# Layer norm, causal grouped-query ALiBi attention, and softmax-gated LoRA feed-forward

A Trainium2 kernel in raw Bass, and a series of changes to it. Each change is traced through the code, then its result is given.

For each batch the kernel normalises `x`, transposes it, runs attention one key/value group at a time over eight 128-row tiles, and ends with a second layer norm and a gated low-rank block. `PREPARE`, `GROUP` and `LAST_GROUP` are lists of plan entries; the tensor, scalar, vector and gpsimd engines each walk the same list through `follow` and execute the entries they have a function for. Every fp32 operand of an attention product is split into a high and a low float32r part: PE first transposes all but the values and the attention output into one of three `turn_ps` banks, ACT writes the high part, DVE writes the low part. Order between engines comes only from semaphores, whose targets are mostly computed from `COUNTS`, the number of increments each phase makes. The buffer `probs` is reused for raw LoRA weights, normalised `x`, and raw keys and values.

## The inputs

The reference program's inputs, by name, type and shape:

~~~text
L0_attn_x: float32 [2, 1024, 512]
L0_attn_Wq: float32 [4096, 512]
L0_attn_Wk: float32 [1024, 512]
L0_attn_Wv: float32 [1024, 512]
L0_attn_Wo: float32 [512, 4096]
L0_attn_q_norm_w: float32 [128]
L0_attn_k_norm_w: float32 [128]
L0_ffn_A: float32 [8, 16, 512]
L0_ffn_B: float32 [8, 512, 16]
L0_ffn_Wr: float32 [8, 512]
L0_ffn_br: float32 [8]
~~~

## The kernel

This version passes the check below.

~~~python
import itertools
import math
from contextlib import ExitStack
import numpy as np
import concourse.bass as bass
from concourse import mybir
ALU = mybir.AluOpType
ACT = mybir.ActivationFunctionType
F32 = mybir.dt.float32
F32R = mybir.dt.float32r
P = 128
LN_EPS = 1e-5
RMS_EPS = 1e-6
NEG_INF = -1e30
LORA_SCALING = 32 / 16
BIG = 3e38
def alibi_slopes(n_heads):
    start = 2 ** (-2 ** (-(math.log2(n_heads) - 3)))
    return np.array([start * start ** i for i in range(n_heads)], dtype=np.float32)
def attention_lora_block(nc, x, Wq, Wk, Wv, Wo, q_norm_w, k_norm_w, A, B, Wr, br, out):
    NB, S, DM = x.shape
    HD = q_norm_w.shape[0]
    H = Wq.shape[0] // HD
    NG = Wk.shape[0] // HD
    G = H // NG
    NE, RK, _ = A.shape
    NT = S // P
    C = DM // P
    W512 = G * HD
    assert HD == P and W512 == 512 and DM == 512 and NE * RK == P and S == 1024
    slopes = alibi_slopes(H)
    CARRIERS = 16
    RING = 3
    LAG = RING - 1
    def q_parts(s):
        return [("q_part", s, c) for c in range(C)] + [("square_q", s), ("inv_q", s)]
    def step(s, following):
        more_q = range(1, NT + 2 if following else NT)
        n = s
        turn = [("turn", "p", s - 1, j) for j in range(n)]
        value = [("values", s - 1, j) for j in range(n)]
        middle = [[turn[j + LAG], value[j]] for j in range(n - LAG)]
        last = value[max(0, n - LAG):]
        m = len(middle)
        cuts = [0, (m + 2) // 3, (2 * m + 2) // 3, m]
        part = [sum(middle[cuts[i]:cuts[i + 1]], []) for i in range(3)]
        weights = [[], [], [], []]
        if s == 0:
            weights = [[("turn", "wo", 0), ("turn", "wo", 1)], [("turn", "wo", 2)], [("turn", "wo", 3)], []]
        if s == NT - 2 and following:
            weights = [[("turn", "wkv", 0)], [("turn", "wkv", 1), ("turn", "wq", 0)], [("turn", "wq", 1), ("turn", "wq", 2)],
                       [("turn", "wq", 3)]]
        plan = [("scores", s, 0)]
        plan += [("y", s - 2)] if s >= 2 else []
        plan += weights[0] + [("exp", s, 0)] + turn[:LAG]
        plan += [("scores", s, 1)]
        plan += ([("norm_q", s + 1)] if s + 1 in more_q else []) + part[0][:2] + [("exp", s, 1)] + weights[1] + part[0][2:]
        plan += [("scores", s, 2), ("invert", s, 0)]
        plan += ([("turn", "q", s + 1)] if s + 1 in more_q else []) + part[1][:2] + weights[2] + [("exp", s, 2)]
        plan += [("normalise", s, 0), ("normalise", s, 1)] + part[1][2:]
        plan += [("scores", s, 3)] + part[2][:2] + weights[3] + [("exp", s, 3)] + part[2][2:]
        q = q_parts(s + 2) if s + 2 in more_q and s + 2 < NT + 2 - (s == NT - 1) else []
        fill = q[:1] if last else []
        for v in last:
            plan += fill + [v]
            q, fill = q[len(fill):], q[len(fill):len(fill) + 1]
        plan += q + [("invert", s, 1), ("normalise", s, 2), ("normalise", s, 3)]
        return plan
    def tail(following):
        n, s = NT, NT - 1
        turn = [("turn", "p", s, j) for j in range(n)]
        value = [("values", s, j) for j in range(n)]
        pair = [[turn[j + LAG], value[j]] for j in range(n - LAG)]
        if not following:
            return [("y", NT - 2)] + turn[:LAG] + sum(pair, []) + value[n - LAG:] + [("y", NT - 1)]
        plan = [("y", NT - 2), ("kv", 0)] + turn[:LAG] + [("kv", 1)] + pair[0] + pair[1] + [("kv", 2)]
        plan += pair[2] + [("kv", 3), ("inv_k",)] + pair[3] + [("table", 0)] + pair[4] + pair[5]
        plan += [("norm_k",), ("turn", "k", 0), value[n - 2], ("turn", "k", 1), value[n - 1], ("split_v",)]
        return plan + q_parts(NT + 1) + [("table", 1), ("y", NT - 1), ("table", 2), ("table", 3)]
    PREPARE = ([("turn", "wkv", i) for i in range(C // 2)] + [("turn", "wq", c) for c in range(C)]
               + [("table", 0)] + [("kv", i) for i in range(NT // 2)] + [("inv_k",)] + q_parts(NT)
               + [("norm_k",), ("turn", "k", 0), ("turn", "k", 1), ("split_v",), ("norm_q", NT), ("turn", "q", NT)]
               + q_parts(NT + 1) + [("table", h) for h in range(1, G)])
    GROUP = sum((step(s, True) for s in range(NT)), []) + tail(True)
    LAST_GROUP = sum((step(s, False) for s in range(NT)), []) + tail(False)
    UNIT_X, UNIT_LOW, n = {}, {}, 0
    for i in range(NT + 3):
        if i < NT:
            UNIT_X[i], n = n, n + 1
        if 0 <= i - 3 < NT:
            UNIT_LOW[i - 3], n = n, n + 1
    def signals(kind):
        return tuple(sum(x[0] == kind for x in plan) for plan in (PREPARE, GROUP, LAST_GROUP))
    q_counts = tuple(sum(x[0] == "q_part" and x[2] == C - 1 for x in plan) for plan in (PREPARE, GROUP, LAST_GROUP))
    COUNTS = {
        "turned": (3, NT, *signals("turn"), 2 * NT),
        "hi_done": (0, NT, *signals("turn"), 0),
        "lo_done": (3, NT, *signals("turn"), 2 * NT),
        "ln_stats": (0, NT, 0, 0, 0, NT), "ln_moments": (0, NT, 0, 0, 0, NT), "ln_var_eps": (0, 2, 0, 0, 0, 2),
        "ln_rstd": (0, 2, 0, 0, 0, 2), "xn_ready": (0, NT, 0, 0, 0, NT),
        "bias_ready": (0, 0, *signals("table"), 0),
        "kv_full": (0, 0, *signals("kv"), 0), "kv_squares": (0, 0, *signals("kv"), 0),
        "kv_copied": (0, 0, *signals("kv"), 0),
        "k_sum_eps": (0, 0, *signals("inv_k"), 0), "k_inv": (0, 0, *signals("inv_k"), 0),
        "k_normed": (0, 0, *signals("norm_k"), 0),
        "v_hi_done": (0, 0, *signals("split_v"), 0), "v_lo_done": (0, 0, *signals("split_v"), 0),
        "q_full": (0, 0, *q_counts, 0), "q_squares": (0, 0, *q_counts, 0), "q_sum_eps": (0, 0, *q_counts, 0),
        "q_inv": (0, 0, *q_counts, 0), "q_normed": (0, 0, *signals("norm_q"), 0),
        "s_full": (0, 0, *signals("scores"), 0), "s_max": (0, 0, *signals("scores"), 0),
        "p_exp": (0, 0, *signals("exp"), 0), "p_inv": (0, 0, *signals("invert"), 0),
        "p_ready": (0, 0, *signals("normalise"), 0),
        "o_full": (0, 0, *signals("y"), 0), "o_hi": (0, 0, *signals("y"), 0), "o_lo": (0, 0, *signals("y"), 0),
        "y_full": (0, 0, *signals("y"), 0), "y_added": (0, 0, *signals("y"), 0),
        "f_full": (0, 0, 0, 0, 0, NT), "f_max": (0, 0, 0, 0, 0, NT), "f_exp": (0, 0, 0, 0, 0, NT),
        "f_inv": (0, 0, 0, 0, 0, NT), "f_gate": (0, 0, 0, 0, 0, NT), "f_low": (0, 0, 0, 0, 0, NT),
        "f_out": (0, 0, 0, 0, 0, NT), "f_added": (0, 0, 0, 0, 0, NT),
    }
    def batch_at(name, b):
        pro, ln, prep, grp, last, ffn = COUNTS[name]
        return b * (ln + prep + (NG - 1) * grp + last + ffn) + pro
    def ln_at(name, b):
        return batch_at(name, b)
    def prepare_at(name, b):
        return batch_at(name, b) + COUNTS[name][1]
    def group_at(name, b, g):
        pro, ln, prep, grp, last, ffn = COUNTS[name]
        return batch_at(name, b) + g * grp + (ln + prep)
    def ffn_at(name, b):
        pro, ln, prep, grp, last, ffn = COUNTS[name]
        return batch_at(name, b) + (ln + prep + (NG - 1) * grp + last)
    def units(plan):
        return {x[1:]: n for n, x in enumerate(x for x in plan if x[0] == "turn")}
    def piece(s, j):
        return s * (s + 1) // 2 + j
    def follow(work, plan):
        for kind, *what in plan:
            if kind in work:
                work[kind](*what)
    with ExitStack() as ctx:
        def sb(name, shape, dt=F32):
            return ctx.enter_context(nc.sbuf_tensor(name, shape, dt))
        def psum(name, shape):
            return ctx.enter_context(nc.psum_tensor(name, shape, F32))
        def sem(name):
            return ctx.enter_context(nc.semaphore(name))
        xnT_hi = sb("xnT_hi", [P, C, S], F32R)
        xnT_lo = sb("xnT_lo", [P, C, S], F32R)
        y = sb("y", [P, NT, DM])
        wqT_hi = sb("wqT_hi", [P, C, W512], F32R)
        wqT_lo = sb("wqT_lo", [P, C, W512], F32R)
        wkvT_hi = sb("wkvT_hi", [P, C, 2 * HD], F32R)
        wkvT_lo = sb("wkvT_lo", [P, C, 2 * HD], F32R)
        woT_hi = sb("woT_hi", [P, G, DM], F32R)
        woT_lo = sb("woT_lo", [P, G, DM], F32R)
        wq_raw = sb("wq_raw", [P, G, DM])
        wkv_raw = sb("wkv_raw", [P, 2, DM])
        wo_raw = sb("wo_raw", [P, C, W512])
        kT_hi = sb("kT_hi", [P, S], F32R)
        kT_lo = sb("kT_lo", [P, S], F32R)
        v_hi = sb("v_hi", [P, NT, HD], F32R)
        v_lo = sb("v_lo", [P, NT, HD], F32R)
        rel = sb("rel", [P, S])
        bias = sb("bias", [P, G, S])
        probs = sb("probs", [P, 2, G, S])
        qn = sb("qn", [P, G, HD])
        qT_hi = sb("qT_hi", [P, 2, G, P], F32R)
        qT_lo = sb("qT_lo", [P, 2, G, P], F32R)
        pT_hi = sb("pT_hi", [P, RING, G * P], F32R)
        pT_lo = sb("pT_lo", [P, RING, G * P], F32R)
        oT_hi = sb("oT_hi", [P, G, P], F32R)
        oT_lo = sb("oT_lo", [P, G, P], F32R)
        arT = sb("arT", [P, C, P + NE])
        bT = sb("bT", [P, DM])
        ident = sb("ident", [P, P])
        slope_row = sb("slope_row", [P, H])
        minus_half = sb("minus_half", [P, NT])
        ln_eps = sb("ln_eps", [P, NT // 2])
        rms_eps = sb("rms_eps", [P, NT])
        scratch = sb("scratch", [P, CARRIERS, 1])
        wq_norm = sb("wq_norm", [P, 1])
        wk_norm = sb("wk_norm", [P, 1])
        wk_scaled = sb("wk_scaled", [P, 1])
        br_row = sb("br_row", [P, NE])
        stats = sb("stats", [P, NT, 6])
        moments = sb("moments", [P, NT, 2])
        var_eps = sb("var_eps", [P, NT])
        rstd = sb("rstd", [P, NT])
        k_sum = sb("k_sum", [P, NT])
        k_sum_eps_t = sb("k_sum_eps_t", [P, NT])
        k_inv_t = sb("k_inv_t", [P, NT])
        q_sum = sb("q_sum", [P, G])
        q_sum_eps_t = sb("q_sum_eps_t", [P, G])
        q_inv_t = sb("q_inv_t", [P, G])
        neg_max = sb("neg_max", [P, 2, G])
        p_sum = sb("p_sum", [P, 2, G])
        p_inv_t = sb("p_inv_t", [P, 2, G])
        f_neg_max = sb("f_neg_max", [P, NT])
        f_sum = sb("f_sum", [P, NT])
        f_inv_t = sb("f_inv_t", [P, NT])
        slots = probs[:].rearrange("p a h s -> p (a h) s")
        kv_raw = probs[:, 0, 0:2, :].rearrange("p a (t d) -> p (a t) d", d=2 * HD)
        k_norm = probs[:, 0, 2, :].rearrange("p (t d) -> p t d", d=HD)
        x_normed = slots[:, :, 0:DM]
        x_turned = slots[:, :, DM:2 * DM]
        low_gated = bias[:, 0, :].rearrange("p (t n) -> p t n", n=P)
        low_turned = bias[:, 1, :].rearrange("p (t n) -> p t n", n=P)
        a_raw = slots[:, 0, 0:DM]
        wr_raw = slots[0:NE, 1, 0:DM]
        b_raw = slots[:, 2, 0:DM].rearrange("p (o h r) -> p o h r", o=C, r=RK)
        f_logits, f_weights, f_gates = (
            bias[:, 2, i * NT * NE:(i + 1) * NT * NE].rearrange("p (t n) -> p t n", n=NE) for i in range(3))
        s_ps = psum("s_ps", [P, 1024])
        turn_ps = [psum(f"turn_ps{i}", [P, 512]) for i in range(RING)]
        q_ps = psum("q_ps", [P, 512])
        o_ps = psum("o_ps", [P, 512])
        y_ps = psum("y_ps", [P, 512])
        sems = {name: sem(name) for name in COUNTS}
        ident_ready = sem("ident_ready")
        rel_ready = sem("rel_ready")
        tables_ready = sem("tables_ready")
        wk_scaled_ready = sem("wk_scaled_ready")
        pool_step = sem("pool_step")
        small_loaded = sem("small_loaded")
        ffn_loaded = sem("ffn_loaded")
        x_loaded = [sem(f"x_loaded{i}") for i in range(NT // 2)]
        wkv_loaded = sem("wkv_loaded")
        wq_loaded = sem("wq_loaded")
        wo_loaded = sem("wo_loaded")
        stored = sem("stored")
        block = ctx.enter_context(nc.Block())
        def run_plans(engine, run, b, with_group=False):
            def prepared(name):
                return prepare_at(name, b) + (COUNTS[name][2] - COUNTS[name][3])
            run(PREPARE, prepared, lambda name: prepare_at(name, b), *([0] if with_group else []))
            with engine.Fori(0, NG - 1) as g:
                run(GROUP, lambda name: group_at(name, b, g), lambda name: group_at(name, b, g),
                    *([g + 1] if with_group else []))
            run(LAST_GROUP, lambda name: group_at(name, b, NG - 1), lambda name: group_at(name, b, NG - 1),
                *([NG - 1] if with_group else []))
        @block.sync
        def _(sp):
            x_v = x.rearrange("b (t p) d -> b p t d", p=P)
            out_v = out.rearrange("b (t p) d -> b p t d", p=P)
            wq_v = Wq.rearrange("(g h p) d -> g p h d", h=G, p=P)
            wk_v = Wk.rearrange("(g p) d -> g p d", p=P)
            wv_v = Wv.rearrange("(g p) d -> g p d", p=P)
            wo_v = Wo.rearrange("(c p) (g n) -> g p c n", p=P, n=W512)
            def load_wqkv(g):
                sp.dma_start(wkv_raw[:, 0, :], wk_v[g]).then_inc(wkv_loaded, 16)
                sp.dma_start(wkv_raw[:, 1, :], wv_v[g]).then_inc(wkv_loaded, 16)
                sp.dma_start(wq_raw[:], wq_v[g]).then_inc(wq_loaded, 16)
            def load_wo(g):
                sp.dma_start(wo_raw[:], wo_v[g]).then_inc(wo_loaded, 16)
            wo_turned = units(GROUP)["wo", G - 1] + 1
            def load_next(b, g, following):
                sp.wait_ge(sems["turned"], group_at("turned", b, g))
                load_wqkv(following)
                sp.wait_ge(sems["turned"], group_at("turned", b, g) + wo_turned)
                load_wo(following)
            def load_x(b):
                for i in range(NT // 2):
                    sp.dma_start(y[:, 2 * i:2 * i + 2, :], x_v[b, :, 2 * i:2 * i + 2, :]).then_inc(x_loaded[i], 16)
            def store(b):
                for t in range(NT):
                    sp.wait_ge(sems["f_added"], ffn_at("f_added", b) + t + 1)
                    sp.dma_start(out_v[b, :, t, :], y[:, t, :]).then_inc(stored, 16)
            load_x(0)
            load_wqkv(0)
            load_wo(0)
            for b in range(NB):
                with sp.Fori(0, NG - 1) as g:
                    load_next(b, g, g + 1)
                if b < NB - 1:
                    load_next(b, NG - 1, 0)
                store(b)
                sp.wait_ge(stored, 16 * NT * (b + 1))
                if b < NB - 1:
                    load_x(b + 1)
        @block.scalar
        def _(act):
            act.dma_start(a_raw, A.rearrange("h r d -> (h r) d")).then_inc(ffn_loaded, 16)
            act.dma_start(wr_raw, Wr).then_inc(ffn_loaded, 16)
            for o in range(C):
                act.dma_start(b_raw[:, o], B.rearrange("h (o p) r -> o p h r", p=P)[o]).then_inc(ffn_loaded, 16)
            act.dma_start(wq_norm[:], q_norm_w.rearrange("(p a) -> p a", a=1)).then_inc(small_loaded, 16)
            act.dma_start(wk_norm[:], k_norm_w.rearrange("(p a) -> p a", a=1)).then_inc(small_loaded, 16)
            act.dma_start(br_row[:], br.rearrange("(a n) -> a n", a=1).broadcast_to((P, NE))).then_inc(small_loaded, 16)
            act.wait_ge(small_loaded, 48)
            act.wait_ge(wk_scaled_ready, 1)
            def high(base, unit, target, source, scale=None):
                act.wait_ge(sems["turned"], base + unit + 1)
                if scale is None:
                    nc.scalar.activation(target, source, ACT.Copy).then_inc(sems["hi_done"], 1)
                else:
                    nc.scalar.activation(target, source, ACT.Copy, scale=scale).then_inc(sems["hi_done"], 1)
            with act.Fori(0, NB) as b:
                base = ln_at("turned", b)
                for t in range(NT):
                    high(base, t, xnT_hi[:, :, t * P:(t + 1) * P],
                         turn_ps[t % RING][:].rearrange("p (c n) -> p c n", c=C))
                def run(plan, at, start):
                    unit_of = units(plan)
                    base = start("turned")
                    def turn(what, *which):
                        unit = unit_of[(what, *which)]
                        bank = turn_ps[unit % RING][:]
                        if what == "p":
                            high(base, unit, pT_hi[:, piece(*which) % RING, :], bank)
                        elif what == "q":
                            high(base, unit, qT_hi[:, which[0] % 2].rearrange("p h n -> p (h n)"), bank, wq_norm[:])
                        elif what == "k":
                            high(base, unit, kT_hi[:, which[0] * 512:(which[0] + 1) * 512], bank, wk_scaled[:])
                        elif what == "wkv":
                            i = which[0]
                            high(base, unit, wkvT_hi[:, 2 * i:2 * i + 2, :].rearrange("p c n -> p (c n)"), bank)
                        elif what == "wq":
                            high(base, unit, wqT_hi[:, which[0], :], bank)
                        elif what == "wo":
                            high(base, unit, woT_hi[:, which[0], :], bank)
                    def exp(s, h):
                        n = s * G + h
                        L = (s + 1) * P
                        act.wait_ge(sems["s_max"], at("s_max") + n + 1)
                        row = probs[:, s % 2, h, 0:L]
                        nc.scalar.activation(row, row, ACT.Exp, bias=neg_max[:, s % 2, h:h + 1], scale=-1.0,
                                             accum_out=p_sum[:, s % 2, h:h + 1]).then_inc(sems["p_exp"], 1)
                    def square_q(s):
                        act.wait_ge(sems["q_full"], at("q_full") + s - 1)
                        for h in range(G):
                            last = nc.scalar.activation(qn[:, h, :], q_ps[:, h * HD:(h + 1) * HD], ACT.Square,
                                                        accum_out=q_sum[:, h:h + 1])
                        last.then_inc(sems["q_squares"], 1)
                    def kv(i):
                        act.wait_ge(sems["kv_full"], start("kv_full") + i + 1)
                        for t in range(2):
                            last = nc.scalar.activation(k_norm[:, 2 * i + t, :], s_ps[:, 512 * (i % 2) + t * 2 * HD:][:, 0:HD],
                                                        ACT.Square, accum_out=k_sum[:, 2 * i + t:2 * i + t + 1])
                        last.then_inc(sems["kv_squares"], 1)
                    def split_v():
                        act.wait_ge(sems["kv_copied"], start("kv_copied") + NT // 2)
                        if plan is GROUP:
                            act.wait_ge(sems["o_full"], at("o_full") + NT)
                        nc.scalar.activation(v_hi[:], kv_raw[:, :, HD:2 * HD], ACT.Copy).then_inc(sems["v_hi_done"], 1)
                    def values(s, j):
                        if j == s:
                            act.wait_ge(sems["o_full"], at("o_full") + s + 1)
                            nc.scalar.activation(oT_hi[:].rearrange("p h n -> p (h n)"), o_ps[:],
                                                 ACT.Copy).then_inc(sems["o_hi"], 1)
                    follow({"turn": turn, "exp": exp, "square_q": square_q, "kv": kv, "split_v": split_v,
                            "values": values}, plan)
                run_plans(act, run, b)
                for t in range(NT):
                    act.wait_ge(sems["f_max"], ffn_at("f_max", b) + t + 1)
                    nc.scalar.activation(f_weights[:, t, :], f_logits[:, t, :], ACT.Exp, bias=f_neg_max[:, t:t + 1],
                                         scale=-1.0, accum_out=f_sum[:, t:t + 1]).then_inc(sems["f_exp"], 1)
        @block.gpsimd
        def _(pool):
            nc.gpsimd.memset(ident[:], 0.0).then_inc(pool_step, 1)
            nc.gpsimd.iota(rel[:], [[1, S]], base=-(S - P), channel_multiplier=-1,
                           allow_small_or_imprecise_dtypes=True).then_inc(pool_step, 1)
            pool.wait_ge(pool_step, 2)
            nc.gpsimd.affine_select(out=ident[:], in_=ident[:], compare_op=ALU.not_equal, fill=1.0, base=0,
                                    pattern=[[-1, P]], channel_multiplier=1).then_inc(ident_ready, 1)
            nc.gpsimd.affine_select(out=rel[:], in_=rel[:], compare_op=ALU.is_ge, fill=NEG_INF, base=S - P,
                                    pattern=[[-1, S]], channel_multiplier=1).then_inc(rel_ready, 1)
            pool.wait_ge(rel_ready, 1)
            pool.wait_ge(tables_ready, 1)
            def inverse_root(base_eps, target, eps_t, source, eps, n, name_eps, name_out):
                nc.gpsimd.tensor_tensor(eps_t, source, eps, ALU.add).then_inc(sems[name_eps], 1)
                pool.wait_ge(sems[name_eps], base_eps + 1)
                nc.gpsimd.tensor_tensor(target, eps_t, minus_half[:, 0:n], ALU.pow).then_inc(sems[name_out], 1)
            def layer_norm(at):
                half = NT // 2
                for i in range(2):
                    r = slice(i * half, (i + 1) * half)
                    pool.wait_ge(sems["ln_moments"], at("ln_moments") + half * (i + 1))
                    inverse_root(at("ln_var_eps") + i, rstd[:, r], var_eps[:, r], moments[:, r, 1], ln_eps[:], half,
                                 "ln_var_eps", "ln_rstd")
            with pool.Fori(0, NB) as b:
                layer_norm(lambda name: ln_at(name, b))
                def run(plan, at, start, g):
                    def inv_q(s):
                        n = at("q_sum_eps") + s - 2
                        pool.wait_ge(sems["q_squares"], at("q_squares") + s - 1)
                        inverse_root(n, q_inv_t[:], q_sum_eps_t[:], q_sum[:], rms_eps[:, 0:G], G, "q_sum_eps", "q_inv")
                    def inv_k():
                        pool.wait_ge(sems["kv_squares"], start("kv_squares") + NT // 2)
                        inverse_root(start("k_sum_eps"), k_inv_t[:], k_sum_eps_t[:], k_sum[:], rms_eps[:], NT,
                                     "k_sum_eps", "k_inv")
                    def normalise(s, h):
                        L = (s + 1) * P
                        if h % 2 == 0:
                            pool.wait_ge(sems["p_inv"], at("p_inv") + 2 * s + h // 2 + 1)
                        row = probs[:, s % 2, h, 0:L]
                        nc.gpsimd.tensor_tensor(row, row, p_inv_t[:, s % 2, h:h + 1].to_broadcast((P, L)),
                                                ALU.mult).then_inc(sems["p_ready"], 1)
                    def table(h):
                        if h == 0:
                            pool.wait_ge(sems["turned"], start("turned") + 1)
                        if plan is GROUP:
                            pool.wait_ge(sems["s_max"], at("s_max") + (NT - 1) * G + h + 1)
                        nc.gpsimd.tensor_tensor(bias[:, h, :], rel[:],
                                                slope_row[:, bass.ds(g * G + h, 1)].to_broadcast((P, S)),
                                                ALU.mult).then_inc(sems["bias_ready"], 1)
                    follow({"inv_q": inv_q, "inv_k": inv_k, "normalise": normalise, "table": table}, plan)
                run_plans(pool, run, b, True)
                layer_norm(lambda name: ffn_at(name, b))
        @block.vector
        def _(dve):
            nc.vector.memset(minus_half[:], -0.5)
            nc.vector.memset(ln_eps[:], LN_EPS)
            nc.vector.memset(rms_eps[:], HD * RMS_EPS)
            for h in range(H):
                last = nc.vector.memset(slope_row[:, h:h + 1], float(slopes[h]))
            last.then_inc(tables_ready, 1)
            dve.wait_ge(small_loaded, 48)
            carriers = itertools.count()
            def alone():
                nc.vector.memset(scratch[:, next(carriers) % CARRIERS, :], 0.0)
            nc.vector.tensor_scalar(wk_scaled[:], wk_norm[:], math.sqrt(HD), None, ALU.mult).then_inc(wk_scaled_ready, 1)
            dve.wait_ge(wk_scaled_ready, 1)
            dve.wait_ge(sems["turned"], 1)
            nc.vector.tensor_copy(arT[:, :, 0:P], turn_ps[0][:].rearrange("p (c n) -> p c n", c=C)).then_inc(sems["lo_done"], 1)
            dve.wait_ge(sems["turned"], 2)
            nc.vector.tensor_copy(arT[:, :, P:P + NE], turn_ps[1][:, 0:C * NE].rearrange("p (c n) -> p c n", c=C)).then_inc(sems["lo_done"], 1)
            dve.wait_ge(sems["turned"], 3)
            nc.vector.tensor_copy(bT[:], turn_ps[2][:]).then_inc(sems["lo_done"], 1)
            def layer_norm(at, ready):
                half = NT // 2
                for i in range(2):
                    for t in range(i * half, (i + 1) * half):
                        ready(t)
                        nc.vector.bn_stats(stats[:, t, :], y[:, t, :]).then_inc(sems["ln_stats"], 1)
                    for t in range(i * half, (i + 1) * half):
                        dve.wait_ge(sems["ln_stats"], at("ln_stats") + t + 1)
                        alone()
                        nc.vector.bn_aggr(moments[:, t, :], stats[:, t, :]).then_inc(sems["ln_moments"], 1)
                for t in range(NT):
                    if t % half == 0:
                        dve.wait_ge(sems["ln_rstd"], at("ln_rstd") + t // half + 1)
                    nc.vector.tensor_scalar(x_normed[:, t, :], y[:, t, :], moments[:, t, 0:1], rstd[:, t:t + 1],
                                            ALU.subtract, ALU.mult).then_inc(sems["xn_ready"], 1)
            def low(base, unit, target, source, high, scale=None):
                dve.wait_ge(sems["hi_done"], base + unit + 1)
                if scale is None:
                    nc.vector.tensor_tensor(target, source, high.bitcast(F32), ALU.subtract).then_inc(sems["lo_done"], 1)
                else:
                    nc.vector.scalar_tensor_tensor(target, source, scale, high.bitcast(F32), ALU.mult,
                                                   ALU.subtract).then_inc(sems["lo_done"], 1)
            with dve.Fori(0, NB) as b:
                def x_ready(t):
                    if t % 2 == 0:
                        dve.wait_ge(x_loaded[t // 2], b * 16 + 16)
                layer_norm(lambda name: ln_at(name, b), x_ready)
                base = ln_at("hi_done", b)
                for t in range(NT):
                    cols = slice(t * P, (t + 1) * P)
                    low(base, t, xnT_lo[:, :, cols], turn_ps[t % RING][:].rearrange("p (c n) -> p c n", c=C),
                        xnT_hi[:, :, cols])
                def run(plan, at, start):
                    unit_of = units(plan)
                    base = start("hi_done")
                    def turn(what, *which):
                        unit = unit_of[(what, *which)]
                        bank = turn_ps[unit % RING][:]
                        if what == "p":
                            r = piece(*which) % RING
                            low(base, unit, pT_lo[:, r, :], bank, pT_hi[:, r, :])
                        elif what == "q":
                            flat = "p h n -> p (h n)"
                            low(base, unit, qT_lo[:, which[0] % 2].rearrange(flat), bank, qT_hi[:, which[0] % 2].rearrange(flat),
                                wq_norm[:])
                        elif what == "k":
                            cols = slice(which[0] * 512, (which[0] + 1) * 512)
                            low(base, unit, kT_lo[:, cols], bank, kT_hi[:, cols], wk_scaled[:])
                        elif what == "wkv":
                            chunks = slice(2 * which[0], 2 * which[0] + 2)
                            low(base, unit, wkvT_lo[:, chunks, :].rearrange("p c n -> p (c n)"), bank,
                                wkvT_hi[:, chunks, :].rearrange("p c n -> p (c n)"))
                        elif what == "wq":
                            low(base, unit, wqT_lo[:, which[0], :], bank, wqT_hi[:, which[0], :])
                        elif what == "wo":
                            low(base, unit, woT_lo[:, which[0], :], bank, woT_hi[:, which[0], :])
                    def scores(s, h):
                        n = s * G + h
                        L = (s + 1) * P
                        if s == 0:
                            dve.wait_ge(sems["bias_ready"], at("bias_ready") - G + h + 1)
                        dve.wait_ge(sems["s_full"], at("s_full") + n + 1)
                        alone()
                        at_col = 512 * (h % 2) if L <= 512 else 0
                        nc.vector.tensor_tensor_reduce(
                            out=probs[:, s % 2, h, 0:L], in0=s_ps[:, at_col:at_col + L], in1=bias[:, h, S - L:S],
                            scale=-1.0, scalar=BIG, op0=ALU.add, op1=ALU.min,
                            accum_out=neg_max[:, s % 2, h:h + 1]).then_inc(sems["s_max"], 1)
                    def invert(s, i):
                        n = s * G + 2 * i + 1
                        dve.wait_ge(sems["p_exp"], at("p_exp") + n + 1)
                        nc.vector.reciprocal(p_inv_t[:, s % 2, 2 * i:2 * i + 2],
                                             p_sum[:, s % 2, 2 * i:2 * i + 2]).then_inc(sems["p_inv"], 1)
                    def norm_q(s):
                        dve.wait_ge(sems["q_inv"], at("q_inv") + s - 1)
                        nc.vector.tensor_tensor(qn[:], q_ps[:].rearrange("p (h d) -> p h d", h=G),
                                                q_inv_t[:].unsqueeze(2).to_broadcast((P, G, HD)),
                                                ALU.mult).then_inc(sems["q_normed"], 1)
                    def kv(i):
                        dve.wait_ge(sems["kv_squares"], start("kv_squares") + i + 1)
                        nc.vector.tensor_copy(kv_raw[:, 2 * i:2 * i + 2, :],
                                              s_ps[:, 512 * (i % 2):512 * (i % 2 + 1)].rearrange("p (t n) -> p t n", t=2))\
                            .then_inc(sems["kv_copied"], 1)
                    def norm_k():
                        dve.wait_ge(sems["kv_copied"], start("kv_copied") + NT // 2)
                        dve.wait_ge(sems["k_inv"], start("k_inv") + 1)
                        nc.vector.tensor_tensor(k_norm[:], kv_raw[:, :, 0:HD],
                                                k_inv_t[:].unsqueeze(2).to_broadcast((P, NT, HD)),
                                                ALU.mult).then_inc(sems["k_normed"], 1)
                    def split_v():
                        dve.wait_ge(sems["v_hi_done"], start("v_hi_done") + 1)
                        nc.vector.tensor_tensor(v_lo[:], kv_raw[:, :, HD:2 * HD], v_hi[:].bitcast(F32),
                                                ALU.subtract).then_inc(sems["v_lo_done"], 1)
                    def values(s, j):
                        if j == s:
                            dve.wait_ge(sems["o_hi"], at("o_hi") + s + 1)
                            nc.vector.tensor_tensor(oT_lo[:].rearrange("p h n -> p (h n)"), o_ps[:],
                                                    oT_hi[:].rearrange("p h n -> p (h n)").bitcast(F32),
                                                    ALU.subtract).then_inc(sems["o_lo"], 1)
                    def add_y(s):
                        dve.wait_ge(sems["y_full"], at("y_full") + s + 1)
                        nc.vector.tensor_tensor(y[:, s, :], y_ps[:], y[:, s, :], ALU.add).then_inc(sems["y_added"], 1)
                    follow({"turn": turn, "scores": scores, "invert": invert, "norm_q": norm_q, "kv": kv, "norm_k": norm_k,
                            "split_v": split_v, "values": values, "y": add_y}, plan)
                run_plans(dve, run, b)
                def fat(name):
                    return ffn_at(name, b)
                def y_ready(t):
                    if t == 0:
                        dve.wait_ge(sems["y_added"], fat("y_added"))
                layer_norm(fat, y_ready)
                for i in range(NT + 4):
                    if i < NT:
                        dve.wait_ge(sems["turned"], fat("turned") + UNIT_X[i] + 1)
                        nc.vector.tensor_copy(x_turned[:, i, :], turn_ps[UNIT_X[i] % RING][:]).then_inc(sems["lo_done"], 1)
                    if 0 <= i - 1 < NT:
                        t = i - 1
                        dve.wait_ge(sems["f_full"], fat("f_full") + t + 1)
                        alone()
                        nc.vector.tensor_tensor_reduce(
                            out=f_logits[:, t, :], in0=(q_ps, o_ps)[t % 2][:, P:P + NE], in1=br_row[:], scale=-1.0,
                            scalar=BIG, op0=ALU.add, op1=ALU.min, accum_out=f_neg_max[:, t:t + 1]).then_inc(sems["f_max"], 1)
                    if 0 <= i - 2 < NT:
                        t = i - 2
                        dve.wait_ge(sems["f_exp"], fat("f_exp") + t + 1)
                        nc.vector.reciprocal(f_inv_t[:, t:t + 1], f_sum[:, t:t + 1]).then_inc(sems["f_inv"], 1)
                        dve.wait_ge(sems["f_inv"], fat("f_inv") + t + 1)
                        nc.vector.tensor_scalar(f_gates[:, t, :], f_weights[:, t, :], f_inv_t[:, t:t + 1],
                                                NE * LORA_SCALING, ALU.mult, ALU.mult).then_inc(sems["f_gate"], 1)
                        dve.wait_ge(sems["f_gate"], fat("f_gate") + t + 1)
                        nc.vector.tensor_tensor(low_gated[:, t, :].rearrange("p (h r) -> p h r", r=RK),
                                                (q_ps, o_ps)[t % 2][:, 0:P].rearrange("p (h r) -> p h r", r=RK),
                                                f_gates[:, t, :].unsqueeze(2).to_broadcast((P, NE, RK)),
                                                ALU.mult).then_inc(sems["f_low"], 1)
                    if 0 <= i - 3 < NT:
                        t = i - 3
                        dve.wait_ge(sems["turned"], fat("turned") + UNIT_LOW[t] + 1)
                        nc.vector.tensor_copy(low_turned[:, t, :], turn_ps[UNIT_LOW[t] % RING][:, 0:P]).then_inc(sems["lo_done"], 1)
                    if 0 <= i - 4 < NT:
                        t = i - 4
                        dve.wait_ge(sems["f_out"], fat("f_out") + t + 1)
                        nc.vector.tensor_tensor(y[:, t, :], y_ps[:], y[:, t, :], ALU.add).then_inc(sems["f_added"], 1)
        @block.tensor
        def _(pe):
            def turn(base, unit, sources, start_free=None):
                if base is not None:
                    pe.wait_ge(sems["lo_done"], base + max(0, unit - RING + 1))
                width = sources[0].shape[0]
                for i, source in enumerate(sources):
                    last = nc.tensor.transpose(turn_ps[unit % RING][0:source.shape[1], i * width:(i + 1) * width],
                                               source, ident[0:width, 0:width])
                last.then_inc(sems["turned"], 1)
            def split_product(target, pairs, start=True, stop=True):
                for i, ((a_hi, a_lo), (b_hi, b_lo)) in enumerate(pairs):
                    for k, (a, m) in enumerate(((a_hi, b_hi), (a_hi, b_lo), (a_lo, b_hi))):
                        last = nc.tensor.matmul(target, a, m, start=start and i == 0 and k == 0,
                                                stop=stop and i == len(pairs) - 1 and k == 2)
                return last
            pe.wait_ge(ident_ready, 1)
            pe.wait_ge(ffn_loaded, 16 * (2 + C))
            turn(None, 0, [a_raw[:, c * P:(c + 1) * P] for c in range(C)])
            turn(None, 1, [wr_raw[:, c * P:(c + 1) * P] for c in range(C)])
            turn(None, 2, [b_raw[:, o].rearrange("p h r -> p (h r)") for o in range(C)])
            with pe.Fori(0, NB) as b:
                base = ln_at("lo_done", b)
                for t in range(NT):
                    pe.wait_ge(sems["xn_ready"], ln_at("xn_ready", b) + t + 1)
                    turn(base, t, [x_normed[:, t, c * P:(c + 1) * P] for c in range(C)])
                def run(plan, at, start, g):
                    unit_of = units(plan)
                    base = start("lo_done")
                    ready = b * NG + g + 1
                    def turn_what(what, *which):
                        unit = unit_of[(what, *which)]
                        if what == "p":
                            s, j = which
                            if j == 0:
                                pe.wait_ge(sems["p_ready"], at("p_ready") + (s + 1) * G)
                            sources = [probs[:, s % 2, h, j * P:(j + 1) * P] for h in range(G)]
                        elif what == "q":
                            pe.wait_ge(sems["q_normed"], at("q_normed") + which[0])
                            sources = [qn[:, h, :] for h in range(G)]
                        elif what == "k":
                            if which[0] == 0:
                                pe.wait_ge(sems["k_normed"], start("k_normed") + 1)
                            sources = [k_norm[:, t, :] for t in range(4 * which[0], 4 * which[0] + 4)]
                        elif what == "wkv":
                            if which[0] == 0:
                                pe.wait_ge(wkv_loaded, 32 * ready)
                            sources = [wkv_raw[:, m, c * P:(c + 1) * P]
                                       for c in (2 * which[0], 2 * which[0] + 1) for m in range(2)]
                        elif what == "wq":
                            if which[0] == 0:
                                pe.wait_ge(wq_loaded, 16 * ready)
                            sources = [wq_raw[:, h, which[0] * P:(which[0] + 1) * P] for h in range(G)]
                        elif what == "wo":
                            if which[0] == 0:
                                pe.wait_ge(wo_loaded, 16 * (ready if plan is LAST_GROUP else ready - 1))
                            sources = [wo_raw[:, c, which[0] * P:(which[0] + 1) * P] for c in range(C)]
                        turn(base, unit, sources)
                    def q_part(s, c):
                        if c == 0:
                            if plan is PREPARE and s == NT:
                                pe.wait_ge(sems["lo_done"], base + unit_of["wq", C - 1] + 1)
                            elif plan is GROUP and s == NT:
                                pe.wait_ge(sems["lo_done"], base + unit_of["wq", C - 1] + 1)
                            if not (plan is PREPARE and s == NT):
                                pe.wait_ge(sems["q_normed"], at("q_normed") + s - 1)
                        tok = slice(s % NT * P, (s % NT + 1) * P)
                        last = split_product(q_ps[:], [((xnT_hi[:, c, tok], xnT_lo[:, c, tok]), (wqT_hi[:, c, :], wqT_lo[:, c, :]))],
                                             start=c == 0, stop=c == C - 1)
                        if c == C - 1:
                            last.then_inc(sems["q_full"], 1)
                    def scores(s, h):
                        L = (s + 1) * P
                        n = s * G + h
                        if h == 0 and s == 0:
                            pe.wait_ge(sems["lo_done"], base)
                        elif h == 0:
                            pe.wait_ge(sems["lo_done"], base + unit_of["q", s] + 1)
                        if L > 512:
                            pe.wait_ge(sems["s_max"], at("s_max") + n)
                        elif n >= 2:
                            pe.wait_ge(sems["s_max"], at("s_max") + n - 1)
                        for c in range(0, L, 512):
                            w = min(512, L - c)
                            at_col = 512 * (h % 2) if L <= 512 else c
                            last = split_product(s_ps[:, at_col:at_col + w],
                                                 [((qT_hi[:, s % 2, h, :], qT_lo[:, s % 2, h, :]),
                                                   (kT_hi[:, c:c + w], kT_lo[:, c:c + w]))])
                        last.then_inc(sems["s_full"], 1)
                    def kv(i):
                        if i == 0 and plan is PREPARE:
                            pe.wait_ge(sems["lo_done"], base + unit_of["wkv", C // 2 - 1] + 1)
                        elif i == 0:
                            pe.wait_ge(sems["s_max"], at("s_max") + NT * G)
                        if i >= 2:
                            pe.wait_ge(sems["kv_copied"], start("kv_copied") + i - 1)
                        for t in range(2):
                            tok = slice((2 * i + t) * P, (2 * i + t + 1) * P)
                            col = 512 * (i % 2) + t * 2 * HD
                            last = split_product(s_ps[:, col:col + 2 * HD],
                                                 [((xnT_hi[:, c, tok], xnT_lo[:, c, tok]), (wkvT_hi[:, c, :], wkvT_lo[:, c, :]))
                                                  for c in range(C)])
                        last.then_inc(sems["kv_full"], 1)
                    def values(s, j):
                        if s == 0:
                            pe.wait_ge(sems["v_lo_done"], at("v_lo_done"))
                        r = piece(s, j) % RING
                        pe.wait_ge(sems["lo_done"], base + unit_of["p", s, j] + 1)
                        last = split_product(o_ps[:], [((v_hi[:, j, :], v_lo[:, j, :]), (pT_hi[:, r, :], pT_lo[:, r, :]))],
                                             start=j == 0, stop=j == s)
                        if j == s:
                            last.then_inc(sems["o_full"], 1)
                    def y_product(s):
                        pe.wait_ge(sems["o_lo"], at("o_lo") + s + 1)
                        if s == 0:
                            pe.wait_ge(sems["lo_done"], base + unit_of["wo", G - 1] + 1)
                        else:
                            pe.wait_ge(sems["y_added"], at("y_added") + s)
                        split_product(y_ps[:], [((oT_hi[:, h, :], oT_lo[:, h, :]), (woT_hi[:, h, :], woT_lo[:, h, :]))
                                                for h in range(G)]).then_inc(sems["y_full"], 1)
                    follow({"turn": turn_what, "q_part": q_part, "scores": scores, "kv": kv, "values": values,
                            "y": y_product}, plan)
                run_plans(pe, run, b, True)
                def fat(name):
                    return ffn_at(name, b)
                for i in range(NT + 4):
                    if i < NT:
                        pe.wait_ge(sems["xn_ready"], fat("xn_ready") + i + 1)
                        turn(fat("lo_done"), UNIT_X[i], [x_normed[:, i, c * P:(c + 1) * P] for c in range(C)])
                    if 0 <= i - 1 < NT:
                        t = i - 1
                        pe.wait_ge(sems["lo_done"], fat("lo_done") + UNIT_X[t] + 1)
                        if t >= 2:
                            pe.wait_ge(sems["f_low"], fat("f_low") + t - 1)
                        for c in range(C):
                            last = nc.tensor.matmul((q_ps, o_ps)[t % 2][:, 0:P + NE], x_turned[:, t, c * P:(c + 1) * P],
                                                    arT[:, c, :], start=c == 0, stop=c == C - 1)
                        last.then_inc(sems["f_full"], 1)
                    if 0 <= i - 3 < NT:
                        t = i - 3
                        pe.wait_ge(sems["f_low"], fat("f_low") + t + 1)
                        turn(fat("lo_done"), UNIT_LOW[t], [low_gated[:, t, :]])
                    if 0 <= i - 4 < NT:
                        t = i - 4
                        pe.wait_ge(sems["lo_done"], fat("lo_done") + UNIT_LOW[t] + 1)
                        if t:
                            pe.wait_ge(sems["f_added"], fat("f_added") + t)
                        nc.tensor.matmul(y_ps[:], low_turned[:, t, :], bT[:], start=True, stop=True).then_inc(sems["f_out"], 1)
_INS = ["L0_attn_x", "L0_attn_Wq", "L0_attn_Wk", "L0_attn_Wv", "L0_attn_Wo", "L0_attn_q_norm_w", "L0_attn_k_norm_w",
        "L0_ffn_A", "L0_ffn_B", "L0_ffn_Wr", "L0_ffn_br"]
def kernel(**inputs):
    import concourse.bacc as bacc
    from concourse.bass_utils import run_bass_kernel_spmd
    nc = bacc.Bacc("TRN2", target_bir_lowering=False, num_devices=1)
    arrays, args = {}, []
    for name in _INS:
        a = np.ascontiguousarray(inputs[name])
        arrays[f"in_{name}"] = a
        args.append(nc.dram_tensor(f"in_{name}", a.shape, mybir.dt.from_np(a.dtype), kind="ExternalInput").ap())
    shape = inputs["L0_attn_x"].shape
    args.append(nc.dram_tensor("out_0", shape, F32, kind="ExternalOutput").ap())
    attention_lora_block(nc, *args)
    return run_bass_kernel_spmd(nc, [arrays], core_ids=[0]).results[0]["out_0"]
~~~

## The check

Each version is built for the chip and then run in the instruction-level simulator with its race detector on. The run must end, and the outputs must be finite and agree with the reference within bounds. A version can fail by a data race (a PSUM bank conflict among them), a semaphore race, a deadlock, NaN or inf, wrong values, a read of memory that it has not written, or a refusal by the build. The simulator fills memory that was never written with NaN and refuses most reads of bytes that still belong to an earlier tile.

## Change 1, to the kernel above

~~~diff
--- before.py
+++ after.py
@@ -33,7 +33,7 @@
     RING = 3
     LAG = RING - 1
     def q_parts(s):
-        return [("q_part", s, c) for c in range(C)] + [("square_q", s), ("inv_q", s)]
+        return [("q_part", s, c) for c in range(C)] + [("square_q", s)]
     def step(s, following):
         more_q = range(1, NT + 2 if following else NT)
         n = s
@@ -60,12 +60,8 @@
         plan += [("normalise", s, 0), ("normalise", s, 1)] + part[1][2:]
         plan += [("scores", s, 3)] + part[2][:2] + weights[3] + [("exp", s, 3)] + part[2][2:]
         q = q_parts(s + 2) if s + 2 in more_q and s + 2 < NT + 2 - (s == NT - 1) else []
-        fill = q[:1] if last else []
-        for v in last:
-            plan += fill + [v]
-            q, fill = q[len(fill):], q[len(fill):len(fill) + 1]
-        plan += q + [("invert", s, 1), ("normalise", s, 2), ("normalise", s, 3)]
-        return plan
+        plan += q[:1] + last[:-1] + q[1:2] + [("invert", s, 1), ("normalise", s, 2), ("normalise", s, 3)] + last[-1:]
+        return plan + q[2:] + ([("inv_q", s + 2)] if q else [])
     def tail(following):
         n, s = NT, NT - 1
         turn = [("turn", "p", s, j) for j in range(n)]
@@ -73,14 +69,14 @@
         pair = [[turn[j + LAG], value[j]] for j in range(n - LAG)]
         if not following:
             return [("y", NT - 2)] + turn[:LAG] + sum(pair, []) + value[n - LAG:] + [("y", NT - 1)]
-        plan = [("y", NT - 2), ("kv", 0)] + turn[:LAG] + [("kv", 1)] + pair[0] + pair[1] + [("kv", 2)]
+        plan = [("kv", 0), ("y", NT - 2)] + turn[:LAG] + [("kv", 1)] + pair[0] + pair[1] + [("kv", 2)]
         plan += pair[2] + [("kv", 3), ("inv_k",)] + pair[3] + [("table", 0)] + pair[4] + pair[5]
-        plan += [("norm_k",), ("turn", "k", 0), value[n - 2], ("turn", "k", 1), value[n - 1], ("split_v",)]
-        return plan + q_parts(NT + 1) + [("table", 1), ("y", NT - 1), ("table", 2), ("table", 3)]
+        plan += value[n - 2:] + [("norm_k",)] + q_parts(NT + 1)[:2] + [("split_v",)] + q_parts(NT + 1)[2:]
+        return plan + [("inv_q", NT + 1), ("turn", "k", 0), ("turn", "k", 1), ("table", 1), ("y", NT - 1), ("table", 2), ("table", 3)]
     PREPARE = ([("turn", "wkv", i) for i in range(C // 2)] + [("turn", "wq", c) for c in range(C)]
-               + [("table", 0)] + [("kv", i) for i in range(NT // 2)] + [("inv_k",)] + q_parts(NT)
+               + [("table", 0)] + [("kv", i) for i in range(NT // 2)] + [("inv_k",)] + q_parts(NT) + [("inv_q", NT)]
                + [("norm_k",), ("turn", "k", 0), ("turn", "k", 1), ("split_v",), ("norm_q", NT), ("turn", "q", NT)]
-               + q_parts(NT + 1) + [("table", h) for h in range(1, G)])
+               + q_parts(NT + 1) + [("inv_q", NT + 1)] + [("table", h) for h in range(1, G)])
     GROUP = sum((step(s, True) for s in range(NT)), []) + tail(True)
     LAST_GROUP = sum((step(s, False) for s in range(NT)), []) + tail(False)
     UNIT_X, UNIT_LOW, n = {}, {}, 0
~~~

The change takes `inv_q` out of `q_parts` into explicit plan entries, moves the last `values` entry in `step` behind `normalise`, and reorders `tail`. Two things are to be checked: whether each `square_q` is followed by exactly one `inv_q`, so that `q_inv` advances as `COUNTS` says, and whether `kT_hi` and `kT_lo` from the later `turn` entries are complete before the next group's `scores` read them.

In `GROUP` a `step` appends `("inv_q", s + 2)` when `q` is non-empty, which is s = 0 to 6, and `tail` adds `("inv_q", NT + 1)`: eight. `LAST_GROUP` has s = 0 to 5, six, and `PREPARE` names two. `q_counts` counts the last `q_part` of each tile: 2, 8 and 6. Each `inv_q` stands behind its `square_q` and waits on `q_squares`. The following `inv_q` is held by `q_squares`, `q_full`, `q_normed` and, through `norm_q`, the previous `q_inv`. Counts and order hold.

`GROUP` has 56 `turn` entries: 36 p, 8 q, 4 wo, 2 wkv, 4 wq and 2 k. The k turns are now units 54 and 55. ACT writes `kT_hi`; DVE's `low` waits on `hi_done`, writes `kT_lo` and adds one to `lo_done`. The next group's `scores(0, 0)` waits for `lo_done` at `base`, 56 above the previous start, so both halves are complete. The old keys are safe because those transposes follow `scores(7, 3)` on PE, and the Trainium skill's "TensorE: Matmul & The Clock Gate" page states that matmuls complete in program order.

Verdict: it passes the check.

Result: the version passed the check.

## Change 2, on top of change 1

~~~diff
--- before.py
+++ after.py
@@ -69,10 +69,10 @@
         pair = [[turn[j + LAG], value[j]] for j in range(n - LAG)]
         if not following:
             return [("y", NT - 2)] + turn[:LAG] + sum(pair, []) + value[n - LAG:] + [("y", NT - 1)]
-        plan = [("kv", 0), ("y", NT - 2)] + turn[:LAG] + [("kv", 1)] + pair[0] + pair[1] + [("kv", 2)]
+        plan = [("y", NT - 2), ("kv", 0)] + turn[:LAG] + [("kv", 1)] + pair[0] + pair[1] + [("kv", 2)]
         plan += pair[2] + [("kv", 3), ("inv_k",)] + pair[3] + [("table", 0)] + pair[4] + pair[5]
-        plan += value[n - 2:] + [("norm_k",)] + q_parts(NT + 1)[:2] + [("split_v",)] + q_parts(NT + 1)[2:]
-        return plan + [("inv_q", NT + 1), ("turn", "k", 0), ("turn", "k", 1), ("table", 1), ("y", NT - 1), ("table", 2), ("table", 3)]
+        plan += [("norm_k",), ("turn", "k", 0), value[n - 2], ("turn", "k", 1), value[n - 1], ("split_v",)]
+        return plan + q_parts(NT + 1) + [("inv_q", NT + 1), ("table", 1), ("y", NT - 1), ("table", 2), ("table", 3)]
     PREPARE = ([("turn", "wkv", i) for i in range(C // 2)] + [("turn", "wq", c) for c in range(C)]
                + [("table", 0)] + [("kv", i) for i in range(NT // 2)] + [("inv_k",)] + q_parts(NT) + [("inv_q", NT)]
                + [("norm_k",), ("turn", "k", 0), ("turn", "k", 1), ("split_v",), ("norm_q", NT), ("turn", "q", NT)]
~~~

The change reorders `tail`, putting `y` before the first `kv`, the `k` turns among the last `values`, and `split_v` before the whole of `q_parts`. Two things are to be checked: whether `tail` issues `inv_q` exactly once for its `q_parts`, as the `q_inv` entry of `COUNTS` requires, and whether `split_v` overwrites `v_hi` and `v_lo` only after the group's last `values` product has read them.

`q_parts` here returns four `q_part` entries and one `square_q`. `tail` uses the list once, as `q_parts(NT + 1)`, and follows it with one `("inv_q", NT + 1)`. Steps 0 to 6 give seven more, so `GROUP` raises `q_inv` by 8, the middle value of `q_counts`. Its add on Pool waits for `q_squares` at + 8. That follows `q_full`, whose first `q_part` waits for `q_normed` at + 8, and `norm_q(8)` waited for `q_inv` at + 7. The earlier `pow` has therefore finished with `q_sum_eps_t`.

`values(s, j)` adds to `o_full` when `j == s`, eight times per group, the last being `values(7, 7)`. In `GROUP`, ACT's `split_v` waits for `at("o_full") + NT`, at + 8, before writing `v_hi`. PE completes matmuls in program order, so `values(7, 6)`, which precedes it, has also read its operands. DVE's `split_v` waits for `v_hi_done` before writing `v_lo`, which places that write behind the same product. PE reaches `values(7, 7)` without needing `split_v`, so the wait closes no circle.

Verdict: it passes the check.

Result: the version passed the check.

## Change 3, on top of change 2

~~~diff
--- before.py
+++ after.py
@@ -33,7 +33,7 @@
     RING = 3
     LAG = RING - 1
     def q_parts(s):
-        return [("q_part", s, c) for c in range(C)] + [("square_q", s)]
+        return [("q_part", s, c) for c in range(C)] + [("square_q", s), ("inv_q", s)]
     def step(s, following):
         more_q = range(1, NT + 2 if following else NT)
         n = s
~~~

The change appends an `inv_q` entry to the list that `q_parts` returns, and leaves the plans that call it as they are. Two things are to be checked: whether `q_sum_eps` and `q_inv` rise in each plan by the amount that `q_counts` gives, and whether every write of `q_inv_t` by `inverse_root` is ordered against the `norm_q` that reads it.

`q_counts` counts final `q_part` entries, 2, 8 and 6. The callers keep their explicit entries, so the plans now hold 4, 16 and 12 `inv_q` entries. In `PREPARE`, `q_parts(NT) + [("inv_q", NT)]` puts two `inv_q(8)` side by side on Pool. With at = 2 - 8 = -6, both wait for `q_squares` at 1. The first adds into `q_sum_eps_t`, waits for `q_sum_eps` at 1, and starts the `pow` that reads it. The second finds `q_squares` already at 1 and writes `q_sum_eps_t` again. The waits cover the first add but not the `pow`, which signals `q_inv`. That write races with the read.

The order of `q_inv_t` is lost too. The two `pow` results bring `q_inv` to 2, the target of `norm_q(1)`, before `inv_q(9)`. The Pool pair is met first, inside one pair of entries. On a chip that pair alone is harmless: the Trainium skill's "GPSIMD Engine Reference" page has each core finish its share before the next instruction. The early `q_inv` is not.

Verdict: it fails with a data race.

Result: the version failed with a data race.

~~~text
RaceCondition: Single-core race (core 0)
WRITE(q_sum_eps_t) without proper synchronization with prior op READ(q_sum_eps_t) which is Pool instruction #18, but this WRITE is only synchronized with Pool instructions through #17.
Prior Instruction I-1255 :  PL TensorTensor wait:S[q_sum_eps]>=R[Pool_tmp_1250] out=[dt.float32@q_inv_t_set:[[4, 128], [1, 4]]] in=[dt.float32@q_sum_eps_t_set:[[4, 128], [1, 4]], dt.float32@minus_half_set:[[8, 128], [1, 4]]] op=AluOpType.pow  update:S[q_inv]++1
Current Instruction I-1257 :  PL TensorTensor wait:S[q_squares]>=R[Pool_tmp_1250] out=[dt.float32@q_sum_eps_t_set:[[4, 128], [1, 4]]] in=[dt.float32@q_sum_set:[[4, 128], [1, 4]], dt.float32@rms_eps_set:[[8, 128], [1, 4]]] op=AluOpType.add  update:S[q_sum_eps]++1
~~~

## Change 4, on top of change 2

~~~diff
--- before.py
+++ after.py
@@ -415,27 +415,29 @@
                 nc.vector.memset(scratch[:, next(carriers) % CARRIERS, :], 0.0)
             nc.vector.tensor_scalar(wk_scaled[:], wk_norm[:], math.sqrt(HD), None, ALU.mult).then_inc(wk_scaled_ready, 1)
             dve.wait_ge(wk_scaled_ready, 1)
-            dve.wait_ge(sems["turned"], 1)
-            nc.vector.tensor_copy(arT[:, :, 0:P], turn_ps[0][:].rearrange("p (c n) -> p c n", c=C)).then_inc(sems["lo_done"], 1)
-            dve.wait_ge(sems["turned"], 2)
-            nc.vector.tensor_copy(arT[:, :, P:P + NE], turn_ps[1][:, 0:C * NE].rearrange("p (c n) -> p c n", c=C)).then_inc(sems["lo_done"], 1)
-            dve.wait_ge(sems["turned"], 3)
-            nc.vector.tensor_copy(bT[:], turn_ps[2][:]).then_inc(sems["lo_done"], 1)
             def layer_norm(at, ready):
                 half = NT // 2
-                for i in range(2):
-                    for t in range(i * half, (i + 1) * half):
+                def statistics(tiles):
+                    for t in tiles:
                         ready(t)
                         nc.vector.bn_stats(stats[:, t, :], y[:, t, :]).then_inc(sems["ln_stats"], 1)
-                    for t in range(i * half, (i + 1) * half):
+                def mean_variance(tiles):
+                    for t in tiles:
                         dve.wait_ge(sems["ln_stats"], at("ln_stats") + t + 1)
                         alone()
                         nc.vector.bn_aggr(moments[:, t, :], stats[:, t, :]).then_inc(sems["ln_moments"], 1)
-                for t in range(NT):
-                    if t % half == 0:
-                        dve.wait_ge(sems["ln_rstd"], at("ln_rstd") + t // half + 1)
-                    nc.vector.tensor_scalar(x_normed[:, t, :], y[:, t, :], moments[:, t, 0:1], rstd[:, t:t + 1],
-                                            ALU.subtract, ALU.mult).then_inc(sems["xn_ready"], 1)
+                def normalise(tiles):
+                    dve.wait_ge(sems["ln_rstd"], at("ln_rstd") + tiles[0] // half + 1)
+                    for t in tiles:
+                        nc.vector.tensor_scalar(x_normed[:, t, :], y[:, t, :], moments[:, t, 0:1], rstd[:, t:t + 1],
+                                                ALU.subtract, ALU.mult).then_inc(sems["xn_ready"], 1)
+                first, second = range(half), range(half, NT)
+                statistics(first)
+                mean_variance(first)
+                statistics(second)
+                normalise(first)
+                mean_variance(second)
+                normalise(second)
             def low(base, unit, target, source, high, scale=None):
                 dve.wait_ge(sems["hi_done"], base + unit + 1)
                 if scale is None:
~~~

The change removes the vector engine's three opening copies into `arT` and `bT` with their waits, and reorders `layer_norm` by halves. Two things are to be checked: whether `lo_done` reaches the prologue count of 3 that `COUNTS` gives it and `arT` and `bT` are written before use, and whether `x_normed` is written only after `a_raw`, `wr_raw` and `b_raw` have been transposed.

`COUNTS` still gives `lo_done` a prologue of 3. PE's first loop transpose waits for `lo_done` at `base`, which is 3, while DVE's first `low` needs `hi_done` at 1 and ACT needs `turned` at 4. PE would stop there with `lo_done` at 0, and `arT` and `bT` stay unwritten. That circle shows only once every engine has stopped, and DVE still has work that needs nothing from PE.

`a_raw` is `slots[:, 0, 0:DM]`, and `x_normed[:, 0, :]` is the same bytes of `probs`. PE's first transposes read `a_raw` after `ident_ready` and `ffn_loaded` at 96, and signal `turned`. In front of DVE's first `normalise` write stand waits on `small_loaded`, `wk_scaled_ready`, `x_loaded`, `ln_stats` and `ln_rstd`. Pool raises `ln_rstd` from `ln_moments`, which DVE itself raises to 4 in `mean_variance(first)`. The removed waits on `turned` 1, 2 and 3 were what tied DVE to the transposes. The new order by halves keeps its counts, but the write to `probs` is unordered against PE's read and races with it.

Verdict: it fails with a data race.

Result: the version failed with a data race.

~~~text
RaceCondition: Single-core race (core 0)
WRITE(probs) without proper synchronization with prior op READ(probs) which is PE instruction #1, but this WRITE is only synchronized with PE instructions through #0.
Prior Instruction I-3072 :  PE Matmult wait:S[ffn_loaded]>=96 out=[dt.float32@turn_ps0_set:[[512, 128], [1, 128]]] in=[dt.float32@ident_set:[[128, 128], [1, 128]], dt.float32@probs_set:[[8192, 128], [1, 128]]] start_tensor_calc=True stop_tensor_calc=True is_transpose=True tile_size=(128, 128) tile_position=(0, 0) 
[cut]
~~~

## Change 5, to the kernel above

~~~diff
--- before.py
+++ after.py
@@ -60,12 +60,8 @@
         plan += [("normalise", s, 0), ("normalise", s, 1)] + part[1][2:]
         plan += [("scores", s, 3)] + part[2][:2] + weights[3] + [("exp", s, 3)] + part[2][2:]
         q = q_parts(s + 2) if s + 2 in more_q and s + 2 < NT + 2 - (s == NT - 1) else []
-        fill = q[:1] if last else []
-        for v in last:
-            plan += fill + [v]
-            q, fill = q[len(fill):], q[len(fill):len(fill) + 1]
-        plan += q + [("invert", s, 1), ("normalise", s, 2), ("normalise", s, 3)]
-        return plan
+        plan += q[:1] + last[:-1] + q[1:2] + [("invert", s, 1), ("normalise", s, 2), ("normalise", s, 3)] + last[-1:]
+        return plan + q[2:] + ([("inv_q", s + 2)] if q else [])
     def tail(following):
         n, s = NT, NT - 1
         turn = [("turn", "p", s, j) for j in range(n)]
~~~

The change rewrites the end of `step`, placing two `q_part` entries around the earlier `values`, the last `values` behind `normalise`, then the rest of `q` and an `inv_q` entry. Two things are to be checked: whether the `inv_q` entries per step match the `q_counts` behind `q_sum_eps` and `q_inv`, and whether the moved `values` entry completes `oT_hi` and `oT_lo` before the `y` product that reads them.

`q_parts` still ends in `("inv_q", s)`, so `q` has six entries and `q[2:]` carries that entry. The return line adds `("inv_q", s + 2)` again. `GROUP` then holds 15 `inv_q` entries and `LAST_GROUP` 12, against 8 and 6 in `q_counts`.

The moved `values` entry is sound: ACT writes `oT_hi` after `o_full`, DVE writes `oT_lo` after `o_hi`, and `y_product` waits for `o_lo` at + s + 1.

In step 0 Pool runs four `normalise` entries and then `inv_q(2)` twice. The first waits for `q_squares` at + 1, adds into `q_sum_eps_t`, waits for `q_sum_eps` at + 1, and issues the `pow` that reads it. The second has the same `q_squares` target, already met, and its add overwrites `q_sum_eps_t`. The Pool waits cover the first add, while the `pow` signals `q_inv`, so this write races with its read. Taken alone, two Pool instructions on the same partitions stay in order within each core on a chip. The doubled `q_inv`, though, reaches at + 2, `norm_q(3)`'s target, before `inv_q(3)`.

Verdict: it fails with a data race.

Result: the version failed with a data race.

~~~text
RaceCondition: Single-core race (core 0)
WRITE(q_sum_eps_t) without proper synchronization with prior op READ(q_sum_eps_t) which is Pool instruction #29, but this WRITE is only synchronized with Pool instructions through #28.
Prior Instruction I-1295 :  PL TensorTensor wait:S[q_sum_eps]>=R[Pool_tmp_1290] out=[dt.float32@q_inv_t_set:[[4, 128], [1, 4]]] in=[dt.float32@q_sum_eps_t_set:[[4, 128], [1, 4]], dt.float32@minus_half_set:[[8, 128], [1, 4]]] op=AluOpType.pow  update:S[q_inv]++1
Current Instruction I-1297 :  PL TensorTensor wait:S[q_squares]>=R[Pool_tmp_1290] out=[dt.float32@q_sum_eps_t_set:[[4, 128], [1, 4]]] in=[dt.float32@q_sum_set:[[4, 128], [1, 4]], dt.float32@rms_eps_set:[[8, 128], [1, 4]]] op=AluOpType.add  update:S[q_sum_eps]++1
~~~
